# A change to a kernel

A Trainium2 kernel in raw Bass. Each change is traced through the code before it is run; then its result is given, and at the end why.

## The inputs

The reference program's inputs, by name, type and shape:

~~~text
L0_attn_x: float32 [16, 256, 128]
L0_attn_ln1_w: float32 [128]
L0_attn_ln1_b: float32 [128]
L0_attn_Wqk: float32 [32, 128]
L0_attn_bqk: float32 [32]
L0_attn_Wv: float32 [256, 128]
L0_attn_bv: float32 [256]
L0_attn_Wg: float32 [256, 128]
L0_attn_bg: float32 [256]
L0_attn_Wo: float32 [128, 256]
L0_attn_bo: float32 [128]
L0_attn_ln2_w: float32 [128]
L0_attn_ln2_b: float32 [128]
L0_attn_gamma: float32 [4, 32]
L0_attn_beta: float32 [4, 32]
L0_attn_pos_emb: float32 [65]
L0_ffn_Wr: float32 [128, 8]
L0_ffn_br: float32 [8]
L0_ffn_W1: float32 [8, 128, 512]
L0_ffn_b1: float32 [8, 512]
L0_ffn_g1: float32 [8, 512]
L0_ffn_be1: float32 [8, 512]
L0_ffn_W2: float32 [8, 512, 128]
L0_ffn_b2: float32 [8, 128]
L0_ffn_g2: float32 [8, 128]
L0_ffn_be2: float32 [8, 128]
L1_attn_Wd_q_w: float32 [128, 64]
L1_attn_Wd_q_b: float32 [64]
L1_attn_Wu_q_w: float32 [64, 128]
L1_attn_Wu_q_b: float32 [128]
L1_attn_Wq_r_w: float32 [64, 128]
L1_attn_Wq_r_b: float32 [128]
L1_attn_Wk_r_w: float32 [128, 128]
L1_attn_Wk_r_b: float32 [128]
L1_attn_Wd_kv_w: float32 [128, 64]
L1_attn_Wd_kv_b: float32 [64]
L1_attn_Wu_k_w: float32 [64, 128]
L1_attn_Wu_k_b: float32 [128]
L1_attn_Wu_v_w: float32 [64, 128]
L1_attn_Wu_v_b: float32 [128]
L1_attn_Wo_w: float32 [128, 128]
L1_attn_Wo_b: float32 [128]
L1_ffn_gate_w: float32 [8, 128]
L1_ffn_experts_gate_up: float32 [8, 352, 128]
L1_ffn_experts_down: float32 [8, 128, 176]
L1_ffn_shared_gate_w: float32 [352, 128]
L1_ffn_shared_up_w: float32 [352, 128]
L1_ffn_shared_down_w: float32 [128, 352]
L1_ffn_shared_expert_gate_w: float32 [1, 128]
~~~

## The kernel

This version passes the check below. Parts that the changes do not touch are left out, as marked.

~~~python
from collections import namedtuple
from contextlib import ExitStack
import numpy as np
import concourse.bass as bass
from concourse import mybir
F32 = mybir.dt.float32
F32R = mybir.dt.float32r
U32 = mybir.dt.uint32
I32 = mybir.dt.int32
ALU = mybir.AluOpType
ACT = mybir.ActivationFunctionType
AX = mybir.AxisListType
P = 128
B, S, D = 16, 256, 128
NT = B * S // P
TG = 4
# ... lines 17 to 27 left out
        self.sem, self.base = sem, 0
    def at(self, n):
        return n + self.base
# ... lines 31 to 49 left out
    def __init__(self, tensor, at=0):
        self.tensor, self.at = tensor, at
# ... lines 52 to 64 left out
def ln_stats(dve, p, g, n=TG):
    dve.wait_ge(p.ln_free.sem, p.ln_free.at(g))
    dve.sem_inc(p.dve_passed.sem, 1)
    for j in range(n):
        dve.bn_stats(p.ln_st[:, j, :], p.X[:, g * n + j, :]).then_inc(p.ln_stat.sem, 1)
    dve.wait_ge(p.ln_stat.sem, p.ln_stat.at(2 * n * g + n))
    dve.sem_inc(p.dve_passed.sem, 1)
    for j in range(n):
        dve.bn_aggr(p.ln_mv[:, j, :], p.ln_st[:, j, :]).then_inc(p.ln_stat.sem, 1)
def ln_scale(pool, p, g, n=TG, twice=False):
    per = 6 if twice else 2
    pool.wait_ge(p.ln_stat.sem, p.ln_stat.at(2 * n * (g + 1)))
# ... lines 77 to 100 left out
def x_transpose(pe, p, g, xn, bank, n=TG):
    pe.wait_ge(p.ln_free.sem, p.ln_free.at(g + 1))
    for j in range(n):
        ins = pe.transpose(bank[:, j * P:(j + 1) * P], xn[:, j, :], p.ident)
    ins.then_inc(p.xt.sem, 1)
def x_high(act, p, g, par, bank):
    act.wait_ge(p.xt.sem, p.xt.at(g + 1))
    act.activation(p.xh[:, par, :], bank[:], ACT.Copy).then_inc(p.xhd.sem, 1)
def x_low(dve, p, g, par, bank):
    dve.wait_ge(p.xhd.sem, p.xhd.at(g + 1))
    dve.tensor_tensor(p.xl[:, par, :], bank[:], f32(p.xh[:, par, :]), ALU.subtract).then_inc(p.xld.sem, 1)
NL = 10
def router_logits(pe, p, g, par, bank, wh, wl, n):
    pe.wait_ge(p.xld.sem, p.xld.at(g + 1))
    for j in range(TG):
        c = slice(j * P, (j + 1) * P)
        out = bank[:, j * NL:j * NL + n]
# ... lines 118 to 124 left out
def router_top(dve, p, g, bank, n):
# ... lines 126 to 128 left out
    dve.tensor_copy(lg[:, :, 0:n], bank[:, 0:TG * NL].rearrange("p (j n) -> p j n", n=NL)[:, :, 0:n])\
# ... lines 130 to 157 left out
TOP = 2
REGION = B * S + P
SLOT_TILES = TOP * NT + E
# ... lines 161 to 165 left out
SENDS = [16 * TOP * NT // RING] * RING
EARLY_SENDS = [16 * TOP * TG * sum(1 for g in range(NG) if 1 + g % 3 == n) for n in range(RING)]
NFIN = 21
BITS = 3
def route_x_pe(pe, p, g):
    pe.wait_ge(p.rn_free.sem, p.rn_free.at(g + 1))
    pe.wait_ge(p.route_xc.sem, p.route_xc.at(g))
    for j in range(TG):
        ins = pe.transpose(p.bk[6][:, j * P:(j + 1) * P], p.xs_rows[g % RING][:, j, :], p.ident)
# ... lines 175 to 180 left out
def route_rank_pe(pe, p, g, at=0):
# ... lines 182 to 184 left out
    pe.matmul(out, p.before, m, start=True, stop=False)
# ... lines 186 to 212 left out
def route_apply_dve(dve, p, g):
    if g >= RING:
        dve.wait_ge(p.sent[g % RING].sem, p.sent[g % RING].at(16 * TOP * TG * (g // RING)))
# ... lines 216 to 222 left out
def route_top_dve(dve, p, g, early=False):
# ... lines 224 to 236 left out
    if early:
        dve.tensor_tensor(p.top_d[:, g * TG:(g + 1) * TG, :], p.rt_m[:, :, 0:TOP],
                          p.rt_m[:, :, 0:1].to_broadcast([P, TG, TOP]), ALU.subtract).then_inc(p.route_top.sem, 1)
# ... lines 240 to 246 left out
    for k in range(TOP):
# ... lines 248 to 252 left out
def route_weights_dve(dve, p, g, over):
# ... lines 254 to 258 left out
    dve.scalar_tensor_tensor(out=p.weight[:, bass.ds(g * TG, TG), :], in0=p.rt_e[:, :, 0:TOP], scalar=0.5,
                             in1=p.rt_r[:].unsqueeze(2).to_broadcast([P, TG, TOP]),
                             op0=ALU.mult, op1=ALU.mult).then_inc(p.route_w.sem, 1)
def route_rows_dve(dve, p, g, k, at=0):
# ... lines 263 to 268 left out
    dve.tensor_tensor(p.rt_t[:], p.sel[:, :, tiles_g, :], p.rt_q[:].unsqueeze(1).to_broadcast([P, TOP, TG, E]),
# ... lines 270 to 286 left out
def early_turn_pe(pe, p, g, half):
# ... lines 288 to 291 left out
    for j in range(2):
        ins = pe.transpose(p.bk[5][:, j * P:(j + 1) * P], p.xs_rows[early_row(g)][:, 2 * half + j, :], p.ident)
# ... lines 294 to 320 left out
def early_apply_dve(dve, p, g):
    k = early_row(g)
    if g >= 3:
        dve.wait_ge(p.sent[k].sem, p.sent[k].at(16 * TOP * TG * (g // 3)))
# ... lines 325 to 332 left out
def early_weights_dve(dve, p):
# ... lines 334 to 338 left out
    dve.scalar_tensor_tensor(out=p.weight[:], in0=p.top_e[:], scalar=0.5,
                             in1=p.top_r[:].unsqueeze(2).to_broadcast([P, NT, TOP]),
# ... lines 341 to 391 left out
def combine_rows_dve(dve, p):
    c = p.comb_row
    dve.wait_ge(p.fin.sem, p.fin.at(NFIN))
    dve.tensor_tensor(p.c_move, p.sel[:].rearrange("p k t e -> p (k t) e"),
                      p.e_move[:].unsqueeze(1).to_broadcast([P, TOP * NT, E]), ALU.mult).then_inc(c.sem, 1)
# ... lines 397 to 401 left out
def combine_rows_pool(pool, p, g):
    pool.wait_ge(p.comb.sem, p.comb.at(TOP * TG * g))
    pool.sem_inc(p.pool_passed.sem, 1)
    pool.tensor_copy(p.take_row[:], p.out_row[:, :, bass.ds(g * TG, TG)]).then_inc(p.comb_idx.sem, 1)
def combine_pool(pool, p, g, taken, k):
    pool.wait_ge(p.comb_idx.sem, p.comb_idx.at(g + 1))
    pool.sem_inc(p.pool_passed.sem, 1)
    for j in range(TG):
        pool.indirect_dma_start(taken[k][:, j * D:(j + 1) * D], None, p.ys,
                                bass.IndirectOffsetOnAxis(ap=p.take_row[:, k, j:j + 1], axis=0)).then_inc(p.got.sem, 16)
def combine_group_pool(pool, p, g, taken):
    combine_rows_pool(pool, p, g)
    for k in range(TOP):
# ... lines 415 to 419 left out
def combine_dve(dve, p, g, taken, ks=range(TOP)):
    dve.wait_ge(p.got.sem, p.got.at(16 * TOP * TG * (g + 1)))
    for k in ks:
        dve.wait_ge(p.comb.sem, p.comb.at(TG * (TOP * g + k)))
        for j in range(TG):
            x = p.X[:, g * TG + j, :]
            dve.scalar_tensor_tensor(out=x, in0=taken[k][:, j * D:(j + 1) * D], scalar=p.weight[:, bass.ds(g * TG + j, 1), k],
                                     in1=x, op0=ALU.mult, op1=ALU.add).then_inc(p.comb.sem, 1)
# ... lines 428 to 467 left out
def unit_x_pe(pe, p, k, par):
    pe.wait_ge(p.loaded[par].sem, p.loaded[par].at(8 * TG * (k - par + 2)))
    pe.wait_ge(p.xld.sem, p.xld.at(k))
    for j in range(TG):
        ins = pe.transpose(p.bk[6][:, j * P:(j + 1) * P], p.slots[:, par, j, :], p.ident)
# ... lines 473 to 482 left out
def moe_t2(pe, p, k, j, first):
# ... lines 484 to 486 left out
    for c in range(FC):
        ins = pe.transpose(p.bk[2 + j % 2][:, c * P:(c + 1) * P], p.r[:, j, c * P:(c + 1) * P], p.ident)
# ... lines 489 to 689 left out
def early_rest_pool(pool, p):
# ... lines 691 to 693 left out
    for g in range(NG - 2, NG):
        for k in range(TOP):
# ... lines 696 to 732 left out
def moe_dve_group(dve, p, g, weights):
# ... lines 734 to 738 left out
    route_weights_dve(dve, p, g, TOP)
# ... lines 740 to 828 left out
    act.activation(p.sc[:, bass.ds(e * F, D)], p.bk[2][:, 0:D], ACT.Copy).then_inc(s.sem, 1)
def moe_last_row_pe(pe, p, e):
    pe.wait_ge(p.wts.sem, p.wts.at(NWT * e))
    pe.matmul(p.bk[1][:], p.ones_1[0:1, :], p.w1_last[:, bass.ds(e * F, F)], start=True, stop=True)\
      .then_inc(p.wlast.sem, 1)
def moe_weights_pe(pe, p, e):
    pe.wait_ge(p.wts.sem, p.wts.at(NWT * e + 1))
    for c in range(FC):
        ins = pe.matmul(p.bk[0][:, 0:D], p.ones_f[:], p.w2c[:, bass.ds((e * FC + c) * D, D)],
                        start=(c == 0), stop=(c == FC - 1))
    ins.then_inc(p.wpe.sem, 1)
    pe.wait_ge(p.wcopy.sem, p.wcopy.at(3 * e + 1))
    for c in range(FC):
        ins = pe.matmul(p.bk[2][:, 0:D], p.be1s[:, c * P:(c + 1) * P], p.sc[:, bass.ds((e * FC + c) * D, D)],
                        start=(c == 0), stop=(c == FC - 1))
    ins.then_inc(p.wpe.sem, 1)
I1, SI = 176, 352
ROWS = E * I1 + SI
HRING = 7
E1 = E + 1
NRC = E * I1 // P
NSH = -(-SI // P)
NCH = NSH + NRC
NEAR = 6
assert NRC * P == E * I1
DOWN = NCH * D
def rows_of(c):
    return slice(c * P, min((c + 1) * P, SI)) if c < NSH else slice(SI + (c - NSH) * P, SI + (c - NSH + 1) * P)
def pieces(cs):
    return [(c, e) for c in cs for e in range(E) if e * I1 < (c + 1) * P and (e + 1) * I1 > c * P]
NEAR_PIECES, FAR_PIECES = pieces(range(NEAR)), pieces(range(NEAR, NRC))
def sw_gu(pe, p, g, c, par):
    n, rows = NCH * g + c, rows_of(c)
    m = rows.stop - rows.start
    for w_h, w_l, bank, done, freed in ((p.wgh, p.wgl, p.bk[c % 2], p.gt_rows, p.silu_d),
                                        (p.wuh, p.wul, p.bk[2 + c % 2], p.up_rows, p.hid_d)):
        if not isinstance(n, int) or n >= 2:
            pe.wait_ge(freed.sem, freed.at(n - 1))
        pe.matmul(bank[0:m, :], w_h[:, rows], p.xh[:, par, :], start=True, stop=False)
        pe.matmul(bank[0:m, :], w_l[:, rows], p.xh[:, par, :], start=False, stop=False)
        pe.matmul(bank[0:m, :], w_h[:, rows], p.xl[:, par, :], start=False, stop=True).then_inc(done.sem, 1)
def sw_gates_turn_pe(pe, p, g, par, bank):
    pe.wait_ge(p.rt2.sem, p.rt2.at(7 * g + 7))
    for j in range(TG):
        ins = pe.transpose(bank[0:E, j * P:(j + 1) * P], p.gate1[:, par, j, 0:E], p.ident)
    ins.then_inc(p.gwt.sem, 1)
def sw_down(pe, p, g, c):
    n, rows = NCH * g + c, rows_of(c)
    m = rows.stop - rows.start
    pe.wait_ge(p.hid_d.sem, p.hid_d.at(n + 1))
    bank = p.bk[5 if c < NSH else 4]
    if c == 0:
        pe.wait_ge(p.sh_add.sem, p.sh_add.at(TG * g))
    if c == NSH:
        pe.wait_ge(p.r_add.sem, p.r_add.at(g))
    for j in range(TG):
        ins = pe.matmul(bank[:, j * P:(j + 1) * P], p.hT[0:m, c % HRING, j * P:(j + 1) * P],
                        p.wd[0:m, c * D:(c + 1) * D], start=(c in (0, NSH) and j == 0),
                        stop=(c in (NSH - 1, NCH - 1)), skip_group_check=True)
    if c == NSH - 1:
        ins.then_inc(p.sh_d.sem, 1)
    if c == NCH - 1:
        ins.then_inc(p.r_d.sem, 1)
def sw_x_pe(pe, p, g):
    pe.wait_ge(p.wt_d.sem, p.wt_d.at(g))
    x_transpose(pe, p, g, p.xf, p.bk[6])
def sw_pe_group(pe, p, g, par, last):
    for c in range(2, NCH):
        sw_gu(pe, p, g, c, par)
        sw_down(pe, p, g, c - 2)
        if not last:
            if c == 7:
                sw_x_pe(pe, p, g + 1)
            elif c == 8:
                router_logits(pe, p, g + 1, 1 - par, p.bk[6], p.wr1h[:], p.wr1l[:], NL)
            elif c == 11:
                sw_gates_turn_pe(pe, p, g + 1, 1 - par, p.bk[6])
    for c in range(2):
        if not last:
            sw_gu(pe, p, g + 1, c, 1 - par)
# ... lines 909 to 914 stand in the diff
    sw_gu(pe, p, 0, 1, 0)
    if not prepared:
        sw_gates_turn_pe(pe, p, 0, 0, p.bk[6])
    with pe.Fori(0, NG // 2 - 1) as i:
        sw_pe_group(pe, p, 2 * i, 0, False)
        sw_pe_group(pe, p, 2 * i + 1, 1, False)
    sw_pe_group(pe, p, NG - 2, 0, False)
    sw_pe_group(pe, p, NG - 1, 1, True)
def sw_silu(act, p, g, c):
    rows = rows_of(c)
    n, m = NCH * g + c, rows.stop - rows.start
    act.wait_ge(p.gt_rows.sem, p.gt_rows.at(n + 1))
    if not isinstance(n, int) or n >= 2:
        act.wait_ge(p.hid_d.sem, p.hid_d.at(n - 1))
    act.activation(p.sg[0:m, c % 2, :], p.bk[c % 2][0:m, :], ACT.Silu).then_inc(p.silu_d.sem, 1)
def router_shared_exp(act, p, g):
    act.activation(p.rt_g[:], p.rt_l[:, :, E], ACT.Exp, scale=-1.0).then_inc(p.rtg.sem, 1)
def sw_gates_act(act, p, g, bank):
    act.wait_ge(p.gwt.sem, p.gwt.at(g + 1))
    act.wait_ge(p.w_out.sem, p.w_out.at(16 * g))
    act.activation(p.wT[:], bank[0:E, :], ACT.Copy).then_inc(p.wt_d.sem, 1)
def sw_act_group(act, p, g, par, last):
    for c in range(2, NCH):
        if c == 8 and not last:
            x_high(act, p, g + 1, 1 - par, p.bk[6])
        sw_silu(act, p, g, c)
        if c == 10 and not last:
            router_exp(act, p, g + 1)
            router_shared_exp(act, p, g + 1)
        if c == 12 and not last:
            sw_gates_act(act, p, g + 1, p.bk[6])
    if not last:
        for c in range(2):
            sw_silu(act, p, g + 1, c)
def sw_act(act, p, prepared):
    if not prepared:
        x_high(act, p, 0, 0, p.bk[6])
        router_exp(act, p, 0)
        router_shared_exp(act, p, 0)
    sw_silu(act, p, 0, 0)
    sw_silu(act, p, 0, 1)
    if not prepared:
        sw_gates_act(act, p, 0, p.bk[6])
    with act.Fori(0, NG // 2 - 1) as i:
        sw_act_group(act, p, 2 * i, 0, False)
        sw_act_group(act, p, 2 * i + 1, 1, False)
    sw_act_group(act, p, NG - 2, 0, False)
    sw_act_group(act, p, NG - 1, 1, True)
def sw_spread_sp(sp, p, ps, done):
    for c, e in ps:
        a, z = max(e * I1 - c * P, 0), min((e + 1) * I1 - c * P, P)
        sp.dma_start(p.wb[c][a:z, :], p.wdr[e:e + 1, :].to_broadcast([z - a, W])).then_inc(done.sem, 16)
def sw_weights_sp(sp, p, g, first=False):
    sp.wait_ge(p.wt_d.sem, p.wt_d.at(g + 1))
    if not first:
        sp.wait_ge(p.w_near.sem, p.w_near.at(16 * len(NEAR_PIECES) * g))
        sp.wait_ge(p.w_far.sem, p.w_far.at(16 * len(FAR_PIECES) * g))
    sp.dma_start(p.wdr, p.wT[:]).then_inc(p.w_out.sem, 16)
    sp.wait_ge(p.w_out.sem, p.w_out.at(16 * (g + 1)))
    if not first:
        sp.wait_ge(p.mul_d.sem, p.mul_d.at(NRC * (g - 1) + NEAR))
    sw_spread_sp(sp, p, NEAR_PIECES, p.w_near)
    if not first:
        sp.wait_ge(p.mul_d.sem, p.mul_d.at(NRC * g))
    sw_spread_sp(sp, p, FAR_PIECES, p.w_far)
def sw_store_sp(sp, p, g, out):
    sp.wait_ge(p.r_add.sem, p.r_add.at(g + 1))
    sp.dma_start(out[:, g * TG:(g + 1) * TG, :], tiles(p, g)).then_inc(p.stored.sem, 16)
def sw_sp(sp, p, prepared, out):
    if not prepared:
        sw_weights_sp(sp, p, 0, True)
    for g in range(1, NG):
        sw_weights_sp(sp, p, g)
        if out is not None:
            sw_store_sp(sp, p, g - 1, out)
    if out is not None:
        sw_store_sp(sp, p, NG - 1, out)
def router_shared_gate(dve, p, g, gate):
    dve.wait_ge(p.rtg.sem, p.rtg.at(g + 1))
    dve.tensor_scalar(p.rt_g[:], p.rt_g[:], 2.0, 2.0, ALU.mult, ALU.add).then_inc(p.rt3.sem, 1)
# ... lines 995 to 1026 left out
def sw_dve_group(dve, p, g, par, last, after):
    for c in range(2, NCH):
# ... lines 1029 to 1033 left out
        if not last:
            if c < 2 + TOP and after:
                combine_dve(dve, p, g + 1, p.sw_taken, (c - 2,))
            elif c == 2 + TOP:
                if after:
                    dve.wait_ge(p.comb.sem, p.comb.at(TOP * TG * (g + 2)))
# ... lines 1040 to 1050 left out
def sw_first_dve(dve, p, bank):
    ln_stats(dve, p, 0)
    ln_apply(dve, p, 0, p.xf, P)
    x_low(dve, p, 0, 0, bank)
    router_top(dve, p, 0, bank, NL)
    sw_gates_dve(dve, p, 0, 0)
def sw_dve(dve, p, after):
    if after:
        combine_dve(dve, p, 0, p.sw_taken)
        dve.wait_ge(p.comb.sem, p.comb.at(TOP * TG))
# ... lines 1061 to 1089 left out
NB2 = 2
# ... lines 1091 to 1099 left out
def ga_fold_pe(pe, p, b):
    pe.wait_ge(p.ga_hd.sem, p.ga_hd.at(b + 1))
    pe.sem_inc(p.pe_passed.sem, 1)
    pe.matmul(p.bk[3][0:NQ, :], p.ga_fold[:], flat(p.ga_h[:]), start=True, stop=True).then_inc(p.ga_sw.sem, 1)
def ga_x_pe(pe, p, b):
    pe.wait_ge(p.ga_xc.sem, p.ga_xc.at(b))
    x_transpose(pe, p, b, p.xn[:, 0], p.bk[0], NB2)
def ga_turn_out_pe(pe, p, b):
    pe.wait_ge(p.ga_o.sem, p.ga_o.at(b + 1))
    pe.wait_ge(p.ga_y.sem, p.ga_y.at(5 * b))
    for q in range(NB2 * 2):
        ins = pe.transpose(p.bk[7][:, q * P:(q + 1) * P], p.ga_g[:, q // 2, (q % 2) * P:(q % 2 + 1) * P], p.ident)
    ins.then_inc(p.ga_otp.sem, 1)
def ga_out_pe(pe, p, b):
    pe.wait_ge(p.ga_ot.sem, p.ga_ot.at(b + 1))
    for t in range(NB2):
        for c in range(2):
            q = t * 2 + c
            ins = pe.matmul(p.bk[7][:, t * P:(t + 1) * P], p.ga_t[:, q * P:(q + 1) * P],
                            p.ga_wo[:, c * P:(c + 1) * P], start=(c == 0), stop=(c == 1))
    ins.then_inc(p.ga_wop.sem, 1)
def ga_warm_pe(pe, p, n):
    for _ in range(n // 2):
        pe.matmul(p.bk[3][NQ:P, 0:P], f32(p.w1h[:, 0:NQ]), f32(p.w1h[:, 0:P]), start=True, stop=True)
def ga_route_pe(pe, p, b, place, phase):
    g, odd = divmod(b - 4, 2)
    count_from(p, phase + 1)
    if place == "turned" and not odd and 1 <= g < NG - 2:
        early_rank_pe(pe, p, g - 1)
    elif place == "projected" and not odd and 0 <= g < NG - 2:
        early_turn_pe(pe, p, g, 0)
    elif place == "end" and not odd and 0 <= g < NG - 2:
        early_turn_pe(pe, p, g, 1)
    elif place == "turned_out" and odd and 0 <= g < NG - 2:
        early_logits_pe(pe, p, g)
    count_from(p, phase)
def ga_pe_element(pe, p, b, par, phase, behind=True, last=False):
    rp, vg = p.ga_r[:, par], p.ga_v[:, par]
    ga_warm_pe(pe, p, 2)
    pe.wait_ge(p.ga_rp.sem, p.ga_rp.at(b + 1))
    pe.wait_ge(p.ga_at.sem, p.ga_at.at(2 * b))
    for t in range(NB2):
        c = slice(t * P, (t + 1) * P)
        ins = pe.matmul(p.bk[4][:, S + t * P:S + (t + 1) * P], rp[0:QK, 1, c], rp[0:QK, 0, c], start=True, stop=True)
    ins.then_inc(p.ga_scp.sem, 1)
    ga_warm_pe(pe, p, 2)
    pe.wait_ge(p.ga_o.sem, p.ga_o.at(b))
    pe.sem_inc(p.pe_passed.sem, 1)
    for t in range(NB2):
        ins = pe.transpose(p.bk[6][:, t * NQ:(t + 1) * NQ], rp[:, 1, t * P:(t + 1) * P], p.ident[0:NQ, 0:NQ])
    ins.then_inc(p.ga_lkp.sem, 1)
    ga_route_pe(pe, p, b, "turned", phase)
    ga_warm_pe(pe, p, 2)
    if not last:
        ga_x_pe(pe, p, b + 1)
    if behind:
        ga_warm_pe(pe, p, 2)
        ga_turn_out_pe(pe, p, b - 1)
    ga_route_pe(pe, p, b, "turned_out", phase)
    ga_warm_pe(pe, p, 2)
    pe.wait_ge(p.ga_lk.sem, p.ga_lk.at(b + 1))
    pe.wait_ge(p.ga_kv.sem, p.ga_kv.at(b))
    pe.wait_ge(p.ga_at.sem, p.ga_at.at(2 * b + 1))
    pe.wait_ge(p.ga_vg.sem, p.ga_vg.at(NB2 * b + NB2))
    for t in range(NB2):
        ins = pe.matmul(p.bk[4][0:NQ, 0:H], p.ga_k[:, t * NQ:(t + 1) * NQ], vg[:, t, 0:H],
                        start=(t == 0), stop=(t == NB2 - 1))
    ins.then_inc(p.ga_kvp.sem, 1)
    if not last:
        ga_project_pe(pe, p, b + 1)
    ga_route_pe(pe, p, b, "projected", phase)
    if behind:
        ga_out_pe(pe, p, b - 1)
    if not last:
        ga_fold_pe(pe, p, b + 1)
    pe.wait_ge(p.ga_at.sem, p.ga_at.at(2 * b + 2))
    pe.wait_ge(p.ga_kv.sem, p.ga_kv.at(b + 1))
    for t in range(NB2):
        o, c = p.bk[6][:, t * H:(t + 1) * H], slice(t * P, (t + 1) * P)
        pe.matmul(o, p.ga_a[:, t, :], vg[:, t, 0:H], start=True, stop=False)
# ... lines 1180 to 1186 stand in the diff
    for b in range(B):
        ga_pe_element(pe, p, b, b % 2, phase, behind=b > 0, last=b == B - 1)
    ga_turn_out_pe(pe, p, B - 1)
    ga_out_pe(pe, p, B - 1)
def ga_x_act(act, p, b):
    act.wait_ge(p.xt.sem, p.xt.at(b + 1))
    act.wait_ge(p.ga_vgp.sem, p.ga_vgp.at(NB2 * b))
    act.activation(p.ga_xa[:], p.bk[0][:, 0:S], ACT.Copy).then_inc(p.ga_xc.sem, 1)
def ga_silu_act(act, p, b, par):
    act.wait_ge(p.ga_qkp.sem, p.ga_qkp.at(b + 1))
    act.wait_ge(p.ga_hd.sem, p.ga_hd.at(b))
    act.activation(p.ga_q[:], p.bk[0][:, S:2 * S], ACT.Silu).then_inc(p.ga_qk.sem, 1)
    if not isinstance(b, int) or b >= 1:
        act.wait_ge(p.ga_o.sem, p.ga_o.at(b - 1))
    for t in range(NB2):
        act.wait_ge(p.ga_vgp.sem, p.ga_vgp.at(NB2 * b + t + 1))
        act.activation(p.ga_v[:, par, t, :], p.bk[1 + t][:], ACT.Silu).then_inc(p.ga_vg.sem, 1)
def ga_turn_out_act(act, p, b):
    act.wait_ge(p.ga_otp.sem, p.ga_otp.at(b + 1))
    act.activation(p.ga_t, p.bk[7][:], ACT.Copy).then_inc(p.ga_ot.sem, 1)
def ga_route_act(act, p, b, place, phase):
    g, odd = divmod(b - 4, 2)
    count_from(p, phase + 1)
    if place == "turned" and odd and 0 <= g < NG - 2:
        early_turn_act(act, p, g, 1)
    elif place == "end" and not odd and 0 <= g < NG - 2:
        early_turn_act(act, p, g, 0)
    count_from(p, phase)
def ga_act_element(act, p, b, par, phase, behind=True, last=False):
    act.wait_ge(p.ga_lkp.sem, p.ga_lkp.at(b + 1))
    act.activation(p.ga_k, p.bk[6][:, 0:P], ACT.Copy).then_inc(p.ga_lk.sem, 1)
    ga_route_act(act, p, b, "turned", phase)
    if not last:
        ga_x_act(act, p, b + 1)
    if behind:
        ga_turn_out_act(act, p, b - 1)
    act.wait_ge(p.ga_kvp.sem, p.ga_kvp.at(b + 1))
    act.activation(p.ga_s, p.bk[4][0:NQ, 0:H], ACT.Copy, scale=1.0 / S).then_inc(p.ga_kv.sem, 1)
    if not last:
        ga_silu_act(act, p, b + 1, 1 - par)
    ga_route_act(act, p, b, "end", phase)
def ga_act(act, p, phase):
    ga_x_act(act, p, 0)
    ga_silu_act(act, p, 0, 0)
    for b in range(B):
        ga_act_element(act, p, b, b % 2, phase, behind=b > 0, last=b == B - 1)
    ga_turn_out_act(act, p, B - 1)
def ga_heads_dve(dve, p, b):
    dve.wait_ge(p.ga_qk.sem, p.ga_qk.at(b + 1))
    dve.wait_ge(p.ga_sw.sem, p.ga_sw.at(b))
    dve.tensor_tensor(p.ga_h[:], p.ga_q[:].unsqueeze(1).to_broadcast([P, 2, S]), p.ga_rt[:], ALU.mult)\
       .then_inc(p.ga_hd.sem, 1)
def ga_turned_dve(dve, p, b, par):
    dve.wait_ge(p.ga_sw.sem, p.ga_sw.at(b + 1))
    dve.tensor_tensor(p.ga_r[:, par], p.bk[3][0:NQ, :].rearrange("p (a s) -> p a s", a=2), p.ga_rb[:], ALU.add)\
       .then_inc(p.ga_rp.sem, 1)
def ga_moments_dve(dve, p, b):
    dve.wait_ge(p.ga_wop.sem, p.ga_wop.at(b + 1))
    dve.wait_ge(p.ga_x.sem, p.ga_x.at(NB2 * b))
    dve.tensor_tensor(p.ga_yy, p.bk[7][:, 0:S].rearrange("p (t d) -> p t d", t=NB2),
                      p.ga_bo[:].unsqueeze(1).to_broadcast([P, NB2, D]), ALU.add).then_inc(p.ga_y.sem, 1)
    dve.wait_ge(p.ga_y.sem, p.ga_y.at(5 * b + 1))
    for t in range(NB2):
        dve.bn_stats(p.ga_st[:, t, :], p.ga_yy[:, t, :]).then_inc(p.ga_y.sem, 1)
    dve.wait_ge(p.ga_y.sem, p.ga_y.at(5 * b + 3))
    dve.sem_inc(p.dve_passed.sem, 1)
    for t in range(NB2):
        dve.bn_aggr(p.ga_mv[:, t, :], p.ga_st[:, t, :]).then_inc(p.ga_y.sem, 1)
    dve.wait_ge(p.ga_y.sem, p.ga_y.at(5 * b + 5))
    for t in range(NB2):
        dve.scalar_tensor_tensor(out=p.ga_z[:, t, :], in0=p.ga_yy[:, t, :], scalar=p.ga_mv[:, t, 0:1], in1=p.ga_w2[:],
                                 op0=ALU.subtract, op1=ALU.mult).then_inc(p.ga_yn.sem, 1)
def ga_residual_dve(dve, p, b):
    dve.wait_ge(p.ga_yn.sem, p.ga_yn.at(NB2 * b + NB2))
    dve.wait_ge(p.ga_rs.sem, p.ga_rs.at(2 * b + 2))
    dve.wait_ge(p.ga_px.sem, p.ga_px.at(b + 1))
    for t in range(NB2):
        x = p.X[:, b * NB2 + t, :]
        dve.scalar_tensor_tensor(out=x, in0=p.ga_z[:, t, :], scalar=p.ga_sc[:, t:t + 1], in1=x,
                                 op0=ALU.mult, op1=ALU.add).then_inc(p.ga_x.sem, 1)
# ... lines 1267 to 1280 left out
def ga_dve_element(dve, p, b, par, phase, behind=2, last=False, more=True, group=None):
# ... lines 1282 to 1294 left out
    if group is not None:
        combine_dve(dve, p, group, p.ga_taken)
        dve.wait_ge(p.comb.sem, p.comb.at(TOP * TG * (group + 1)))
# ... lines 1298 to 1314 left out
def ga_dve(dve, p, phase):
# ... lines 1316 to 1319 left out
    dve.wait_ge(p.comb.sem, p.comb.at(TOP * TG))
# ... lines 1321 to 1345 left out
def ga_pool_pair(pool, p, i, phase, first=False, ahead=True, more=True):
    if ahead:
        combine_rows_pool(pool, p, i + 2)
    for k in range(TOP):
# ... lines 1350 to 1404 left out
HALF_BANKS = (6, 0)
# ... lines 1406 to 1428 left out
def at_turn_pe(pe, p, t, which, bank):
    for q in range(NHQ):
        src = p.at_sk[:, which, t, q * HQ:(q + 1) * HQ, :].rearrange("p h r -> p (h r)")
        ins = pe.transpose(bank[:, q * P:(q + 1) * P], src, p.ident)
# ... lines 1433 to 1442 left out
def at_maxima_rows_pe(pe, p, b, half):
    pe.wait_ge(p.at_nm.sem, p.at_nm.at(4 * b + 2 * half + 2))
    bank = p.bk[HALF_BANKS[half]]
    for q in range(NHQ // 2):
        for t in range(NB2):
            src = p.at_sk[:, 0, t, half * NH // 2 + q * HQ:half * NH // 2 + (q + 1) * HQ, :].rearrange("p h r -> p (h r)")
            ins = pe.transpose(bank[:, q * S + t * P:q * S + (t + 1) * P], src, p.ident)
# ... lines 1450 to 1489 left out
def at_out_turn_pe(pe, p, b):
# ... lines 1491 to 1493 left out
    for t in range(NB2):
        for q in range(NHQ):
            ins = pe.transpose(p.bk[OUT_BANKS[t]][:, q * P:(q + 1) * P], p.at_o[:, q, t * P:(t + 1) * P], p.ident)
    ins.then_inc(p.at_otp.sem, 1)
def at_out_back_pe(pe, p, b):
    pe.wait_ge(p.at_on.sem, p.at_on.at(4 * b + 4))
    for t in range(NB2):
        ins = pe.transpose(p.bk[6][:, t * P:(t + 1) * P], p.at_n[:, t, :], p.ident)
# ... lines 1502 to 1592 left out
    for which, c in ((0, HD), (1, 2 * HD)):
# ... lines 1594 to 1706 left out
    for which, c in ((0, 2 * HD), (1, HD)):
# ... lines 1708 to 1806 left out
_PREP = dict(ln_free=NG, ln_stat=2 * NT, ln_rs=2 * NG, xt=NG, xhd=NG, xld=NG, lg=NG, rt1=10 * NG, rt2=7 * NG, rte=NG)
EARLY_USES = dict(rn_rs=NG, rn_both=NG, route_xt=2 * NG, route_xc=2 * NG, route_e=1, route_w=3,
                  **{f"sent_{n}": u for n, u in enumerate(EARLY_SENDS)})
_ROUTE = dict(rn_free=NG, rn_stat=2 * NT, rn_rs=NG // 2, rn_both=NG // 2, route_init=1, route_xt=NG, route_xc=NG, route_lg=NG,
              route_top=10 * NG, route_e=NG, route_sel=3 * NG, route_pos=NG, route_cnt=2 * NG, route_row=4 * NG,
              route_w=3 * NG, **{f"sent_{n}": 16 * TOP * NT // RING for n in range(RING)}, route_n=1, fin=NFIN, zeroed=16 * E,
# ... lines 1813 to 1815 left out
_COMB = dict(comb_idx=NG, got=16 * TOP * NT, comb=TOP * NT)
USES = {
# ... lines 1818 to 1820 left out
    "gau": dict(_COMB, ln_free=B, ln_stat=2 * NT, ln_rs=6 * B, xt=B, ln_both=B, ga_xc=B, ga_qk=B, ga_qkp=B, ga_vg=2 * B,
                ga_vgp=2 * B, ga_hd=B, ga_sw=B, ga_rp=B, ga_lk=B, ga_lkp=B, ga_scp=B, ga_at=2 * B, ga_kv=B,
                ga_kvp=B, ga_o=B, ga_op=B, ga_ot=B, ga_otp=B, ga_y=5 * B, ga_wop=B, ga_rs=2 * B, ga_yn=NB2 * B, ga_px=B, ga_x=NB2 * B),
    "mla": dict(ln_free=B, ln_stat=2 * NT, ln_rs=2 * B, xt=B, at_xc=B, at_ctp=B, at_ct=B, at_krp=B, at_kr=B,
# ... lines 1825 to 1837 left out
TABLES = dict(ident=P, before=P, iota8=E, region0=E, tile0=NT, upto8=E * E, iota72=SLOT_TILES, places=2 * TG,
              neg_but_last=1, wr_f=E, wr_last=E, g1=E * FC, be1=E * FC)
TENSORS = {
# ... lines 1841 to 1854 left out
    "rt_q": ([P, TG, E], F32), "rt_c": ([P, E], F32), "rt_t": ([P, TOP, TG, E], F32), "chosen": ([P, TG, E], F32),
    "counts": ([P, E], F32), "sel": ([P, TOP, NT, E], F32), "row": ([P, TOP, NT], F32), "weight": ([P, NT, TOP], F32),
    "top_d": ([P, NT, TOP], F32), "top_e": ([P, NT, TOP], F32), "top_z": ([P, NT], F32), "top_r": ([P, NT], F32),
    "send_row": ([P, RING, TOP, TG], U32), "take_row": ([P, TOP, TG], U32), "out_row": ([P, TOP, NT], U32),
# ... lines 1859 to 1864 left out
    "c_row": ([P, TOP * NT], F32),
# ... lines 1866 to 1877 left out
def work_space(t):
    at = Space(t.tables)
    w = {n: at.take(P, cols) for n, cols in TABLES.items()}
    at = Space(t.sb_)
    w.update(r=at.take(P, TG, F), rT=at.take(P, 2, F), y=at.take(P, 2, TG, D))
    at = Space(t.sc)
    w.update(yo=at.take(P, 2, TG, D), slots=at.take(P, 2, TG, D), t_ge=at.take(P, SLOT_TILES, E),
             t_skip=at.take(P, SLOT_TILES, E), c_move=at.take(P, TOP * NT, E), xT=flat(t.xf[:]), be1s=t.wd[:, 0:F],
# ... lines 1886 to 1889 left out
    at = Space(t.sb_, 2 * W)
    w.update(sw_taken=(at.take(P, W), at.take(P, W)))
    more = ((Space(t.w1l_f), E), (Space(t.c2b), 2), (Space(t.g2b), 2))
    w.update(w1l=t.w1l_f[:].bitcast(F32R), wb=[room.take(P, W) for room, n in more for _ in range(n)])
    w.update(hT=Space(t.sc).take(P, HRING, W), sg=Space(t.sb_).take(P, 2, W))
    at = Space(t.sb_)
    w.update(ga_xa=at.take(P, S), ga_q=at.take(P, S), ga_h=at.take(P, 2, S), ga_r=at.take(NQ, 2, 2, S), ga_k=at.take(P, P), ga_s=at.take(NQ, H))
    w.update(ga_taken=(at.take(P, W), at.take(P, W)))
    at = Space(t.sc)
    w.update(ga_v=at.take(P, 2, NB2, 2 * H), ga_a1=at.take(P, NB2, P), ga_a=at.take(P, NB2, P),
             ga_g=at.take(P, NB2, H), ga_t=at.take(P, 4 * P))
    at = Space(t.sa, 2 * ROWS)
    w.update(ga_yy=at.take(P, NB2, D), ga_z=at.take(P, NB2, D), ga_st=at.take(P, NB2, 6), ga_mv=at.take(P, NB2, 2),
             ga_ve=at.take(P, NB2), ga_sc=at.take(P, NB2))
    at = Space(t.w2c)
    w.update(at_w=at.take(P, 2 * P), at_last=at.take(P, 2 * P), at_u=at.take(P, 2 * D), at_b=at.take(P, 4 * D),
             at_wo=at.take(P, D), at_bo=at.take(P, D), at_cos=at.take(P, S), at_sin=at.take(P, 2, S // 2))
    at = Space(t.w1h)
    w.update(at_qT=at.take(P, NHQ, S), at_qT2=at.take(P, NHQ, S), at_kT=[at.take(P, NHQ, S) for _ in range(2)])
    at = Space(t.sa)
    w.update(at_e=at.take(P, 4, NB2 * S), at_sk=at.take(P, 2, NB2, NH, HR))
    w.update(at_sk_r=w["at_sk"].bitcast(F32R))
    at = Space(t.sb_)
    w.update(at_v=at.take(P, 2, NB2, NH, HR), at_xa=at.take(P, S), at_c=at.take(P, S), at_r=at.take(P, 2, NB2, D),
             at_s=at.take(P, 2, NB2, D), at_t1=at.take(P, 2, NB2, D))
    at = Space(t.sc)
# ... lines 1916 to 1921 left out
def build(nc, io, phases=PHASES):
    with ExitStack() as ctx:
# ... lines 1924 to 1944 left out
        def _(sp):
# ... lines 1946 to 1985 left out
        def _(pool):
# ... lines 1987 to 2008 left out
        def _(act):
# ... lines 2010 to 2024 left out
        def _(dve):
# ... lines 2026 to 2045 left out
        def _(pe):
# ... lines 2047 to 2068 left out
def first_mixture_layout(inp):
# ... lines 2070 to 2075 left out
    tables = dict(
        ident=np.eye(P, dtype=np.float32), before=(n[:, None] < n[None]).astype(np.float32), iota8=rows(n[:E]),
# ... lines 2078 to 2112 left out
    ga, be = f["gamma"], f["beta"]
# ... lines 2114 to 2164 left out
~~~

## The check

Each version is built for the chip and then run in the instruction-level simulator with its race detector on. The run must end, and the outputs must be finite and agree with the reference within bounds. A version can fail by a data race, a semaphore race, a deadlock, NaN or inf, wrong values, a read of memory that it has not written, or a refusal by the build. The simulator fills memory that was never written with NaN and refuses most reads of bytes that still belong to an earlier tile. The race detector takes semaphore waits and drains, with what follows from them, as order. Queue order serves between TensorE's matmuls and transposes, except in the row-tile case below; on another engine it does not order a compute instruction's write after an earlier compute instruction's read, whatever the distance. It also counts as data races, when nothing orders them, two engines on one PSUM bank and 32-partition quadrant, reads included; two matmuls from different row tiles of one tiling mode into one bank and quadrant; and two Pool instructions in which different Q7 cores both read or both write the same 16 partitions, the cores being counted from each operand's start partition. A wait on an engine's compute instruction covers its earlier compute instructions. Most reads of SBUF or PSUM bytes last written under another tensor's name are refused, padding included.

## Change 1, to the kernel above

~~~diff
--- before.py
+++ after.py
@@ -909,6 +909,7 @@
         sw_down(pe, p, g, NCH - 2 + c)
 def sw_pe(pe, p, prepared):
     if not prepared:
+        paced_warm_pe(pe, p, p.bk[7], 24)
         x_transpose(pe, p, 0, p.xf, p.bk[6])
         router_logits(pe, p, 0, 0, p.bk[6], p.wr1h[:], p.wr1l[:], NL)
     sw_gu(pe, p, 0, 0, 0)
@@ -1180,7 +1181,18 @@
         ins = pe.matmul(o, rp[QK:NQ, 0, c], p.ga_s[QK:NQ, :], start=False, stop=True)
     ins.then_inc(p.ga_op.sem, 1)
     ga_route_pe(pe, p, b, "end", phase)
+def paced_warm_pe(pe, p, bank, n):
+    for _ in range(n):
+        pe.matmul(bank[:, 0:P], p.ident, p.ident, start=True, stop=True)
+    for m in range(1, TOP * TG + 1):
+        pe.wait_ge(p.comb.sem, p.comb.at(m))
+        for _ in range(2):
+            pe.matmul(bank[:, 0:P], p.ident, p.ident, start=True, stop=True)
+    for m in range(1, 2 * NB2 + 1):
+        pe.wait_ge(p.ln_stat.sem, p.ln_stat.at(m))
+        pe.matmul(bank[:, 0:P], p.ident, p.ident, start=True, stop=True)
 def ga_pe(pe, p, phase):
+    paced_warm_pe(pe, p, p.bk[5], 8)
     ga_x_pe(pe, p, 0)
     ga_project_pe(pe, p, 0)
     ga_fold_pe(pe, p, 0)
~~~

### Trace

1. The diff, hunk by hunk.
   - `sw_pe`: when `not prepared`, `paced_warm_pe(pe, p, p.bk[7], 24)` runs before `x_transpose`. It touches `bk[7]`, `p.ident`, `comb` and `ln_stat`.
   - New `paced_warm_pe`: `n` free matmuls, then waits on `comb` 1..8 with two matmuls each, then waits on `ln_stat` 1..4 with one each.
   - `ga_pe`: `paced_warm_pe(pe, p, p.bk[5], 8)` runs before `ga_x_pe`.

2. Operands. `pe.matmul(bank[:, 0:P], p.ident, p.ident, start=True, stop=True)` has K=128, M=128, N=128. The output is 128 fp32 columns, 512 bytes of one 2 KiB bank. Both inputs are the same SBUF table, so dtypes and start partitions agree. `ident` is in `TABLES` (`ident=P`), lives in `t.tables`, and is the identity that the next transposes read. Its load lies in left-out lines. sw needs 24+16+4=44 matmuls, ga 8+16+4=28.

3. Do the `comb` waits in ga ever fail to be met? `TOP * TG` is 8, so m runs 1..8. `combine_dve` increments once per tile, 2 values of k times 4 tiles, so group 0 gives exactly 8. `ga_dve` prints `dve.wait_ge(p.comb.sem, p.comb.at(TOP * TG))`, so DVE itself expects 8 at the start. Trip m=1 follows the first update, m=4 the end of k=0, m=8 the last. The updates need `got`, from Pool's gathers; no printed line there waits on the new PE code. Closed for ga.

4. The `ln_stat` waits: 2*NB2 is 4. In ga, n=2: two `bn_stats` and two `bn_aggr` give 4. In sw, n=4: four `bn_stats` give 4 before any `bn_aggr`. `ln_stats` for g=0 waits `ln_free.at(0)`, the base, which the new code does not hold back. PE then reaches `x_transpose`, waiting `ln_free.at(1)`, later in the same DVE/Pool chain. No cycle.

5. Does sw have `comb` increments when `prepared` is false? `sw_dve` combines only `if after:`. A run with neither flag would stop at `comb.at(1)`. Which pairs the build uses is in left-out lines. After a mixture the tiles need combining before normalization, which fits `after` with not `prepared`; an sw prepared by its predecessor skips the call. The hang remains conditional on an unseen pair.

6. Can different increments meet an intermediate wait? All printed `comb` increments and both `ln_stat` increments come from DVE. The check says a wait on an engine's compute instruction covers its earlier compute instructions, and the waits are `wait_ge`, so running past m is harmless. On the PE, `count_from` is flipped in `ga_route_pe` and restored there; both calls sit outside it. Closed.

7. Banks within each phase. In sw the printed PE code uses `bk[0..3]`, `bk[4]`, `bk[5]` and `bk[6]`; `bk[7]` has no reader there. In ga, `bk[5]` appears in `early_turn_pe`, reached only when g = (b-4)//2 is at least 0, thus b>=4. Its ACT/DVE readers follow PE transposes queued long after the warm matmuls. Within TensorE, queue order serves, and every warm matmul uses the full array, not a different row tile. Closed inside the phases.

8. Stale accumulation bits? The Trainium skill's PSUM page says a starting matmul clears the bank's bits over the written quadrants, and later writes set them. `early_turn_pe` in ga writes `bk[5]` with transposes. No group is open in either bank across the call on printed lines. The values are never read, so nothing wrong flows out.

9. Across phases: in `paced_warm_pe` the first 8 or 24 matmuls have no wait before them, whereas the old first PE work waited on `ln_free.at(1)`, after the combine. A mixture's late ACT or DVE read of `bk[5]` or `bk[7]` would then collide, a conflict of bank and quadrant. Printed mixture lines name `bk[0]`, `bk[1]`, `bk[2]`, `bk[3]` and `bk[6]`, and `early_turn_pe` names `bk[5]`. The bank of its final product and any join between phases are left out. Matmuls after `comb.at(1)` follow the gathers of finished rows, so only the leading burst could be exposed.

10. Weighing: counts, operands and in-phase banks close. The riskiest access is the leading burst into `bk[5]`, and the printed lines show no late reader of it; step 7 closes it only inside the phase. A data race there ranks above the conditional hang of step 5. The forecast is a pass, with a real reservation.

Verdict before the run: it passes the check (chance of passing: 62 in 100).

### Result

The version passed the check. It also gave the right result on a Trainium2 chip.

## Why change 1 passed

A near version failed with a semaphore race:

~~~text
SemaphoreRace: PE (I-14049) waits for semaphore $191 got >= 16, which can be met by Pool (I-2585) (incremented it to 16) and also by Pool (I-2608) (incremented it to 128): on hardware the wait may pass after either.
~~~

From that version to this one:

~~~diff
--- before.py
+++ after.py
@@ -910,5 +910,5 @@
 def sw_pe(pe, p, prepared):
     if not prepared:
-        paced_warm_pe(pe, p, p.bk[7], 4)
+        paced_warm_pe(pe, p, p.bk[7], 24)
         x_transpose(pe, p, 0, p.xf, p.bk[6])
         router_logits(pe, p, 0, 0, p.bk[6], p.wr1h[:], p.wr1l[:], NL)
@@ -1183,16 +1183,15 @@
     ga_route_pe(pe, p, b, "end", phase)
 def paced_warm_pe(pe, p, bank, n):
-    for m in range(1, TOP * TG + 1):
-        pe.wait_ge(p.got.sem, p.got.at(16 * m))
-        for _ in range(n):
-            pe.matmul(bank[:, 0:P], p.ident, p.ident, start=True, stop=True)
+    for _ in range(n):
+        pe.matmul(bank[:, 0:P], p.ident, p.ident, start=True, stop=True)
     for m in range(1, TOP * TG + 1):
         pe.wait_ge(p.comb.sem, p.comb.at(m))
-        pe.matmul(bank[:, 0:P], p.ident, p.ident, start=True, stop=True)
+        for _ in range(2):
+            pe.matmul(bank[:, 0:P], p.ident, p.ident, start=True, stop=True)
     for m in range(1, 2 * NB2 + 1):
         pe.wait_ge(p.ln_stat.sem, p.ln_stat.at(m))
         pe.matmul(bank[:, 0:P], p.ident, p.ident, start=True, stop=True)
 def ga_pe(pe, p, phase):
-    paced_warm_pe(pe, p, p.bk[5], 4)
+    paced_warm_pe(pe, p, p.bk[5], 8)
     ga_x_pe(pe, p, 0)
     ga_project_pe(pe, p, 0)
~~~

The place where it could most easily have broken is which semaphore paces the warm matmuls. The passing version waits on `p.comb.at(m)` and `p.ln_stat.at(m)`. The printed increments of both come from DVE compute instructions: the `scalar_tensor_tensor` in `combine_dve`, and `bn_stats` and `bn_aggr` in `ln_stats`. Each adds 1, so each intermediate value is reached by one engine's instructions in turn.

The near version also waited on `p.got.at(16 * m)` for m from 1 to 8. `got` is raised by 16 by each of the `indirect_dma_start` calls in `combine_pool`: TOP * TG = 8 calls per group, which together raise it by 128. These DMAs are in flight together on one semaphore. The message names the wait for 16, met by Pool (I-2585), which brought it to 16, and also by Pool (I-2608), which brought it to 128.

The deciding rule is in the message and in the Trainium skill's DMA page: with several DMAs in flight on one semaphore, an intermediate value does not show which has landed. Only the full count does, and `combine_dve` waits for that, `16 * TOP * TG * (g + 1)`. The removed `got` loop is the line that failed. No chip run of the near version is shown; its warm matmuls read only `p.ident`, so likely no value would have changed.

The trace in hindsight. The forecast was right. Step 6 decided it: the `comb` and `ln_stat` waits are met by DVE alone. It did not raise the contrast with `got`, whose increments come from DMAs, though step 3 saw that the updates "need `got`, from Pool's gathers". The counts 8, 4, 44 and 28 recount correctly. Step 7 holds on printed lines: `bk[5]` in `early_turn_pe` needs b of at least 4.

Step 2 (the load of `ident`), step 5 (which flag pairs the build uses) and step 9 (the join between phases) rested on left-out lines. The pass settles the hang of step 5 and the bank conflict of step 9 for the build that was checked; the separate chip run gave the right result.

To carry over. When a new wait takes an intermediate value of a semaphore, check what raises it: in-order compute instructions of one engine give each value one meaning, while several DMAs in flight on one semaphore, with no order between them, make only their full count safe.
